# A change to a kernel

A Trainium2 kernel in raw Bass. Each change is traced through the code before it is run; then its result is given, and at the end why.

## The inputs

From the reference program:

~~~python
kernel_name = 'mk_xattn_ffn_d2_seqx_r4_6f47c1'
~~~

The reference program's inputs, by name, type and shape:

~~~text
x: float32 [16, 256, 512]
ctx_2048: float32 [16, 256, 512]
L0_xattn_Wi: float32 [1536, 16]
L0_xattn_bi: float32 [16]
L0_xattn_Wf: float32 [1536, 16]
L0_xattn_bf: float32 [16]
L0_xattn_ln_scale: float32 [512]
L0_ffn_gate_weight: float32 [32, 512]
L0_ffn_gate_up_proj: float32 [32, 384, 512]
L0_ffn_down_proj: float32 [32, 512, 192]
L0_ffn_merge_groups: int32 [32]
L0_ffn_dominant_experts: int32 [8]
L1_xattn_ssm_kernel: float32 [32, 512]
L1_xattn_D: float32 [32]
L1_ffn_gate_w: float32 [512, 7]
L1_ffn_expert_bias: float32 [7]
L1_ffn_shared_w1: float32 [1, 512, 512]
L1_ffn_shared_w2: float32 [1, 256, 512]
L1_ffn_routed_w1: float32 [7, 512, 512]
L1_ffn_routed_w2: float32 [7, 256, 512]
~~~

## The kernel

This version passes the check below. Parts that the changes do not touch are left out, as marked.

~~~python
import itertools
from contextlib import ExitStack
import concourse.bass as bass
from concourse import mybir
F32 = mybir.dt.float32
BF16 = mybir.dt.bfloat16
I32 = mybir.dt.int32
U32 = mybir.dt.uint32
F32R = mybir.dt.float32r
ALU = mybir.AluOpType
ACT = mybir.ActivationFunctionType
AX = mybir.AxisListType.X
P = 128
BANK = 512
class Queue:
    def __init__(self, engine, step):
        self.run, self.step, self.steps, self.passed = engine, step, 0, {}
    def wait_ge(self, sem, value):
        if value > self.passed.get(id(sem), 0):
            self.run.wait_ge(sem, value)
            self.passed[id(sem)] = value
    def settle(self, ins):
        ins.then_inc(self.step, 1)
        self.steps += 1
        self.wait_ge(self.step, self.steps)
class Banks:
    def __init__(self, filled, emptied):
        self.filled, self.emptied = filled, emptied
# ... lines 29 to 32 left out
    def at(self, *key):
        bank, n = self.place[key]
        return bank, self.filled[bank], self.emptied[bank], n
# ... lines 36 to 48 left out
def build_program(nc, io, shapes):
    B, S, D = shapes["x"]
    T = B * S
    KT = D // P
    NH = shapes["bi"][0]
    DH = D // NH
    NE, NG = shapes["gate_weight"][0], shapes["dominant"][0]
# ... lines 56 to 62 left out
    ST = S // P
# ... lines 64 to 70 left out
    PAIRS = NH // 2
# ... lines 72 to 74 left out
    with main:
        named = {}
        def signal(name):
            if name not in named:
                named[name] = main.enter_context(nc.semaphore(name))
            return named[name]
# ... lines 81 to 84 left out
        sp = Queue(nc.sync, signal("sp_step"))
        psum = main.enter_context(nc.psum_tensor("psum", [P, 8 * BANK], F32))
        bank_t = [psum[:, i * BANK:(i + 1) * BANK] for i in range(8)]
        banks = Banks([signal(f"bank{i}_filled") for i in range(8)], [signal(f"bank{i}_emptied") for i in range(8)])
# ... lines 89 to 94 left out
        def sbuf(ctx, name, shape, dt=F32):
            return ctx.enter_context(nc.sbuf_tensor(name, shape, dt))
        ident = sbuf(main, "ident", [P, P])
# ... lines 98 to 103 left out
        ident_made = signal("ident_made")
        dve.run.memset(minus_half[:, :], -0.5)
        dve.run.memset(ident[:, :], 0.0).then_inc(ident_zeroed, 1)
        pool.wait_ge(ident_zeroed, 1)
        pool.run.affine_select(out=ident[:, :], in_=ident[:, :], compare_op=ALU.not_equal,
                               fill=1.0, base=0, pattern=[[-1, P]], channel_multiplier=1).then_inc(ident_made, 1)
        pool.wait_ge(ident_made, 1)
        pe.wait_ge(ident_made, 1)
        ln_variance = signal("ln_variance")
        ln_inverse = signal("ln_inverse")
        norms = itertools.count(1)
        def norm_statistics(src, n, at=0):
# ... lines 116 to 122 left out
        def norm_inverse(n, nth, at=0):
# ... lines 124 to 130 left out
        with both:
# ... lines 132 to 218 left out
            def gate_up_high(b, half, jl):
# ... lines 220 to 224 left out
                act.run.copy(a_t[0][:, jl, :], th[jl % 2][:, :]).then_inc(act_high, 1)
            def gate_up_dve(b, half, jl):
# ... lines 227 to 232 left out
                dve.run.tensor_tensor(tj, tj, t5, ALU.mult).then_inc(emptied, 1)
                dve.wait_ge(emptied, n + 1)
            def share_dve(b, half, jl):
# ... lines 236 to 238 left out
                dve.run.scalar_tensor_tensor(tj, tj, 0.5, bank_t[bank][:, 0:S], ALU.mult, ALU.mult).then_inc(emptied, 1)
            def gate_low_dve(b, half, jl):
# ... lines 241 to 245 left out
                dve.run.tensor_tensor(a_t[1][:, jl, :], tj, a_t[0][:, jl, :].bitcast(F32), ALU.subtract).then_inc(act_low, 1)
            def down_pe(b, half, i):
# ... lines 248 to 250 left out
                for jl in range(JH):
                    pe.wait_ge(act_low, (half * B + b) * JH + jl + 1)
# ... lines 253 to 259 left out
            one = ExitStack()
            with one:
# ... lines 262 to 267 stand in the diff
                ln_s = sb1("ln_s", [P, D])
# ... lines 269 to 275 stand in the diff
                pick = sb1("pick", [P, 2, NI], BF16)
                zero = sb1("zero_f", [NH, S])
                XB = ST * D
                RAW = KT * 2 * FI
                x_all = sb1("x_all", [P, 3 * XB + RAW])
                x_t = [x_all[:, i * XB:(i + 1) * XB].rearrange("p (t d) -> p t d", t=ST) for i in range(4)]
                stages = [x_all[:, 3 * XB:3 * XB + RAW]]
                CB, VB, EB = KT * S, ST * NH * VW, 2 * 3 * P
                spare = sb1("operands", [P, 4 * CB + 2 * VB + 3 * EB + XB])
                c_t = [spare[:, i * CB:(i + 1) * CB].rearrange("p (k n) -> p k n", k=KT) for i in range(2)]
                q_t = [spare[:, (2 + i) * CB:(3 + i) * CB].rearrange("p (k n) -> p k n", k=KT) for i in range(2)]
                v_tok = [spare[:, 4 * CB + i * VB:4 * CB + (i + 1) * VB].rearrange("p (t h c) -> p t h c", t=ST, h=NH)
# ... lines 288 to 293 left out
                fg = sb1("fg", [NH, S])
                ig = sb1("ig", [NH, S])
                la = sb1("la", [NH, S])
                gm = sb1("gm", [GW, S])
                nm = sb1("nm", [NH, S])
                parts = sb1("parts", [GW, 3, S], BF16)
                mg = [sb1(f"mg{i}", [P, 2, S], BF16) for i in range(2)]
                h_t = sb1("h_t", [P, ST, NH, VW])
                us = sb1("us", [P, ST, NH, DH])
# ... lines 303 to 308 stand in the diff
                top = sb1("top", [P, ST, 8])
                nmx = sb1("nmx", [P, ST])
                ex = sb1("ex", [P, ST, NE])
                rep = sb1("rep", [P, ST, NE])
                ssum = sb1("ssum", [P, ST])
                ex3 = sb1("ex3", [P, ST, 3, NE], BF16)
                hs = hsq[:, :, :, :].rearrange("p t h c -> p (t h c)")
                n_if = 3 * KT * 2 * NH
                wif_raw = hs[:, 0:n_if].rearrange("p (c k n) -> p c k n", c=3, k=KT)
                wr_raw = hs[:, n_if:n_if + KT * NE].rearrange("p (k n) -> p k n", k=KT)
# ... lines 319 to 321 left out
                xp = [us[:, :, :, :].rearrange("p t h c -> p t (h c)"), hsq[:, :, :, :].rearrange("p t h c -> p t (h c)"), x_t[2]]
                xn3 = spare[:, 0:XB].rearrange("p (t d) -> p t d", t=ST)
                xn3_t = [spare[:, (1 + i) * XB:(2 + i) * XB].rearrange("p (k n) -> p k n", k=KT) for i in range(2)]
                stage2_loaded = [signal(f"stage2_loaded{i}") for i in range(len(stages2))]
# ... lines 326 to 331 stand in the diff
                    if b < 2:
                        sp.wait_ge(x_moved[b], 32 * len(range(b, B, 4)))
# ... lines 334 to 338 left out
                def fetch_partial(b):
                    sp.wait_ge(x_moved[b % 4], 32 * (b // 4 + 1))
                    if b < 2:
                        sp.wait_ge(xn_ready, B)
                    elif b == 2:
                        sp.wait_ge(x_moved[2], 32 * len(range(2, B, 4)))
# ... lines 345 to 349 left out
                c_loaded = signal("c_loaded")
# ... lines 351 to 357 left out
                setup_zeroed = signal("setup_zeroed")
                patterns_made = signal("patterns_made")
# ... lines 360 to 365 stand in the diff
                xn_ready = signal("xn_ready")
                xn3_ready = signal("xn3_ready")
# ... lines 368 to 372 left out
                decay_exp = signal("decay_exp")
                masked = signal("masked")
# ... lines 375 to 380 stand in the diff
                h_inverse = signal("h_inverse")
                xt_high = signal("xt_high")
# ... lines 383 to 406 stand in the diff
                    yield [("weighted", a, 7)]
                order = operands(0)
                for b in range(B + 2):
                    if b == B:
                        order.append(("fetch_weights", b))
                    for n, slot in enumerate(slots(b)):
                        for stage in slot:
                            if b == B + 1 and stage[0] == "down" and stage[2] == 0:
                                order += [("weights2", i) for i in range(GH)]
                            if 0 <= stage[1] < B:
                                order.append(stage)
                        if b < 2 and n % 2 and 3 * b + n // 2 < GH + JH // PER and n < 6:
                            order.append(("weights", 3 * b + n // 2))
# ... lines 420 to 426 stand in the diff
                    elif name == "weighted":
                        banks.plan((name, *at, b), 4)
                    elif name in ("router", "logits", "turn_shares"):
                        banks.plan((name, b), 7)
                    elif name == "gate_up":
                        banks.plan((name, b, 0, at[0]), 5 + (at[0] % 2 if b >= B - 2 else at[0] == 1))
# ... lines 433 to 438 left out
                def pair_filled(engine, n):
                    if n >= 0:
                        bank, filled, emptied, m = banks.at("weighted", n % PAIRS, n // PAIRS)
                        engine.wait_ge(filled, m + 1)
                def head_rows(h):
                    return slice(h % 4 * DH, (h % 4 + 1) * DH)
                def tensor_attention():
                    pe.wait_ge(setup_made, 1)
# ... lines 447 to 450 left out
                    def all_emptied(stage, b):
                        for t in range(ST):
                            bank, filled, emptied, n = banks.at(stage, b, t)
                            pe.wait_ge(emptied, n + 1)
# ... lines 455 to 466 left out
                    def decays(b, p, piece):
# ... lines 468 to 479 left out
                    for name, b, *at in order:
                        if name == "turn_query":
# ... lines 482 to 485 left out
                            pe.wait_ge(xq_ready, b + 1)
                            for k in range(KT):
# ... lines 488 to 510 stand in the diff
                            pe.wait_ge(emptied, n)
                            pe.wait_ge(norm_log, b + 1)
                            for t in range(ST):
                                ins = pe.run.transpose(bank_t[bank][:, t * NH:(t + 1) * NH], nm[:, t * P:(t + 1) * P],
                                                       ident[0:NH, 0:NH])
# ... lines 516 to 525 left out
                        elif name == "step":
# ... lines 527 to 534 left out
                            for piece in range(2):
                                if s > 0:
                                    scores(b, s - 1, piece)
                                if s < PAIRS:
                                    decays(b, s, piece)
                        elif name == "weighted":
# ... lines 541 to 547 stand in the diff
                            for j in range(2):
                                for st, blk, tt in ((0, 0, 0), (1, 2, 0), (1, 1, 1)):
                                    ins = pe.run.matmul(hv[:, st, j, :], c[:, j, blk * P:(blk + 1) * P],
                                                        v_tok[b % 2][:, tt, 2 * p + j, :], start=(blk != 1), stop=(blk != 2))
                            ins.then_inc(filled, 1)
                        elif name == "turn_x":
# ... lines 554 to 593 left out
                def scalar_attention():
                    act.wait_ge(router_loaded, 64)
                    act.run.copy(w_router[0][:, :, :], wr_raw[:, :, :]).then_inc(router_high, 1)
                    pieces = dict(weight_pieces(0, stages))
                    pieces2 = dict(weight_pieces(1, stages2))
                    for name, b, *at in order:
                        if name == "weights2":
# ... lines 601 to 604 left out
                            for src, parts_ in pieces2[b]:
                                act.run.copy(parts_[0], src).then_inc(weight_high, 1)
                        elif name == "weights":
                            act.wait_ge(stage_loaded[0], loaded_by(b, 1))
                            for src, parts_ in pieces[b]:
                                act.run.copy(parts_[0], src).then_inc(weight_high, 1)
                        elif name == "turn_query":
                            t = at[0]
                            bank, filled, emptied, n = banks.at(name, b, t)
# ... lines 614 to 626 stand in the diff
                            act.run.activation(la[:, :], la[:, :], ACT.Ln, bias=1.0).then_inc(decay_log, 1)
                        elif name == "norms":
# ... lines 629 to 633 left out
                        elif name == "rows":
                            bank, filled, emptied, n = banks.at(name, b)
                            act.wait_ge(filled, n + 1)
                            act.wait_ge(decay_made, 2 * PAIRS * (b - 1))
                            act.run.copy(mg[b % 2][:, :, :], bank_t[bank].rearrange("p (a n) -> p a n", a=2)).then_inc(emptied, 1)
# ... lines 639 to 644 left out
                        elif name == "weighted":
# ... lines 646 to 651 left out
                            act.run.copy(h_t[:, :, 2 * p:2 * p + 2, :],
                                         bank_t[bank][:, 0:ST * 2 * VW].rearrange("p (t h c) -> p t h c", t=ST, h=2)
                                         ).then_inc(emptied, 1)
                        elif name == "sums":
# ... lines 656 to 661 stand in the diff
                            bank, filled, emptied, n = banks.at(name, b, i)
                            act.wait_ge(filled, n + 1)
                            act.run.copy(xn_t1[0][:, :, i * P:(i + 1) * P],
                                         bank_t[bank].rearrange("p (k n) -> p k n", k=KT)).then_inc(xt_high, 1)
                        elif name == "router":
                            bank, filled, emptied, n = banks.at(name, b)
                            act.wait_ge(filled, n + 1)
                            act.run.copy(lgt_s[:, :], bank_t[bank][0:NE, 0:S]).then_inc(emptied, 1)
# ... lines 670 to 678 left out
                        elif name == "gate_up":
                            gate_up_act(b, 0, at[0])
                        elif name == "gate_low":
                            gate_up_high(b, 0, at[0])
                def vector_attention():
                    def per_head(a):
                        return a[:, :, :].unsqueeze(3).broadcast_to([P, ST, NH, DH])
# ... lines 686 to 702 stand in the diff
                        for c in range(3):
                            dve.run.tensor_copy(
                                row_of[:, a, c, :].rearrange("p (r n) -> p r n", n=DH)[:, :, c * NI:(c + 1) * NI],
                                ident_b[0:GW, lo:lo + NH].rearrange("p (i r) -> p r i", r=4))
                    dve.settle(dve.run.tensor_reduce(head_sum[:, :], ident_b[0:NH, 0:NH].rearrange("p (i r) -> p i r", r=4),
                                                     AX, ALU.add))
                    dve.run.tensor_copy(head_in[:, :], head_sum[:, :])
                    dve.wait_ge(gate_w_loaded, 64)
                    for lo in (0, NH):
                        at_ = 32 if lo else 0
                        dve.run.tensor_copy(w_if[:, 0, :, at_:at_ + NH], wif_raw[:, 0, :, lo:lo + NH])
                        ins = dve.run.tensor_tensor(w_if[:, 1, :, at_:at_ + NH], wif_raw[:, 1, :, lo:lo + NH],
                                                    wif_raw[:, 2, :, lo:lo + NH], ALU.add)
                    ins.then_inc(setup_made, 1)
                    dve.wait_ge(router_loaded, 64)
                    dve.settle(dve.run.tensor_copy(merge_f[:, :], merge_i[:, :]))
# ... lines 719 to 725 stand in the diff
                    dve.wait_ge(ssm_loaded, 32)
                    dve.settle(dve.run.memset(pad, 0.0))
# ... lines 728 to 730 left out
                    for name, b, *at in order:
                        x = x_t[b % 4]
                        if name == "weights2":
                            dve.wait_ge(stage2_loaded[b], loaded_by(b, len(stages2)))
                            for m, (src, parts_) in enumerate(pieces2[b]):
                                dve.wait_ge(weight_high, SPLITS + splits_before(b) + m + 1)
                                dve.run.tensor_tensor(parts_[1], src, parts_[0].bitcast(F32), ALU.subtract).then_inc(weight_low, 1)
                        elif name == "weights":
                            dve.wait_ge(stage_loaded[0], loaded_by(b, 1))
                            for m, (src, parts_) in enumerate(pieces[b]):
                                dve.wait_ge(weight_high, splits_before(b) + m + 1)
                                dve.run.tensor_tensor(parts_[1], src, parts_[0].bitcast(F32), ALU.subtract).then_inc(weight_low, 1)
# ... lines 743 to 745 left out
                        elif name == "apply_x":
                            dve.wait_ge(ln_inverse, norm_no["normalise_x", b])
                            if b:
                                bank, filled, emptied, n = banks.at("turn_query", b - 1, ST - 1)
                                dve.wait_ge(filled, n + 1)
                            for i in range(ST):
                                ins = dve.run.tensor_scalar(xq[:, i, :], x[:, i, :], mv[:, i, 0:1], rstd[:, i:i + 1],
                                                            ALU.subtract, ALU.mult)
                            ins.then_inc(xq_ready, 1)
                        elif name == "gates":
                            bank, filled, emptied, n = banks.at(name, b)
# ... lines 757 to 766 stand in the diff
                                for key in (("norms", b - 1), ("rows", b - 1)):
                                    bank, filled, emptied, n = banks.at(*key)
                                    dve.wait_ge(filled, n + 1)
                            dve.settle(dve.run.scalar_tensor_tensor(la[:, :], fg[:, :], 0.0, la[:, :], ALU.min, ALU.subtract))
                            dve.settle(dve.run.tensor_tensor_scan(fg[:, :], la[:, :], zero[:, :], 0.0, ALU.add, ALU.add))
                            dve.settle(dve.run.tensor_tensor(gm[0:NH, :], ig[:, :], fg[:, :], ALU.subtract))
                            dve.settle(dve.run.tensor_tensor_scan(gm[32:32 + NH, :], gm[0:NH, :], gm[0:NH, :], -3.0e38,
                                                                  ALU.max, ALU.max))
                            dve.run.scalar_tensor_tensor(nm[:, :], fg[:, :], -1.0, gm[32:32 + NH, :], ALU.mult,
                                                         ALU.subtract).then_inc(norm_log, 1)
# ... lines 777 to 785 left out
                        elif name == "step" and at[0] > 0:
# ... lines 787 to 790 left out
                            dve.run.scalar_tensor_tensor(c, psum[:, 2 * BANK:4 * BANK].rearrange("p (j c) -> p j c", j=2)[
                                :, :, 0:3 * P], float(DH) ** -0.5, c, ALU.mult, ALU.mult).then_inc(scored, 1)
# ... lines 793 to 803 left out
                        elif name == "spread":
                            dve.wait_ge(h_squared, b + 1)
                            dve.settle(dve.run.tensor_reduce(va[:, :, :], hsq[:, :, :, :], AX, ALU.add))
                            dve.run.scalar_tensor_tensor(va[:, :, :], va[:, :, :], 1.0 / DH, den[:, :, :], ALU.mult,
                                                         ALU.add).then_inc(h_summed, 1)
# ... lines 809 to 826 left out
                        elif name == "turn_x":
# ... lines 828 to 831 left out
                            dve.run.tensor_tensor(xn_t1[1][:, :, i * P:(i + 1) * P],
                                                  bank_t[bank].rearrange("p (k n) -> p k n", k=KT),
                                                  xn_t1[0][:, :, i * P:(i + 1) * P].bitcast(F32), ALU.subtract).then_inc(emptied, 1)
                        elif name == "logits":
# ... lines 836 to 839 left out
                            dve.run.tensor_tensor(lg[:, :, :], tv, nmx[:, :].unsqueeze(2).broadcast_to([P, ST, NE]),
                                                  ALU.subtract).then_inc(emptied, 1)
# ... lines 842 to 873 left out
                def gpsimd_attention():
# ... lines 875 to 879 left out
                    for name, b, *at in order:
                        if name == "normalise_x":
# ... lines 882 to 887 stand in the diff
                            diag = e_t[n % 3][:, :, 0:2 * P]
                            pool.run.affine_select(out=diag, in_=diag, compare_op=ALU.is_ge, fill=0.0, base=0,
                                                   pattern=[[0, 2], [0, 2], [1, P]], channel_multiplier=-1).then_inc(masked, 1)
                        elif name == "sums":
# ... lines 892 to 897 stand in the diff
                        elif name == "spread":
                            pool.wait_ge(h_summed, b + 1)
# ... lines 900 to 902 left out
                def sync_attention():
                    def load_batch(b):
# ... lines 905 to 909 left out
                        if b >= 2:
                            sp.wait_ge(score_made, 2 * PAIRS * (b - 1))
                        sp.run.dma_start(c_t[b % 2][:, :, :], ctr[:, :, b * S:(b + 1) * S]).then_inc(c_loaded, 16)
                    sp.run.dma_start(wif_raw[:, :, :, :], io["w_if"].rearrange("(c k p) n -> p c k n", p=P, c=3)
                                     ).then_inc(gate_w_loaded, 16)
                    sp.run.dma_start(b_if[0:NH, :], io["bi"].rearrange("(n a) -> n a", a=1)).then_inc(gate_w_loaded, 16)
                    sp.run.dma_start(b_if[32:32 + NH, :], io["bf"].rearrange("(n a) -> n a", a=1)).then_inc(gate_w_loaded, 16)
# ... lines 917 to 919 left out
                    for name, b, *at in order:
                        if name == "load":
                            load_batch(b)
                            if b == 0:
                                sp.run.dma_start(dom[:, :], io["dominant"].rearrange("(a n) -> a n", a=1)).then_inc(dom_loaded, 16)
                                sp.run.dma_start(wr_raw[:, :, :], io["gate_weight_t"].rearrange("(k p) n -> p k n", p=P)
                                                 ).then_inc(router_loaded, 16)
                                for c in range(3):
                                    sp.run.dma_start(merge_i[c * NE:(c + 1) * NE, :], io["merge"].rearrange("(n a) -> n a", a=1)
                                                     ).then_inc(router_loaded, 16)
                                sp.run.dma_start(lag0, io["ssm"][:, 0:8]).then_inc(ssm_loaded, 16)
                                sp.run.dma_start(dskip, io["skip"].rearrange("(n a) -> n a", a=1)).then_inc(ssm_loaded, 16)
# ... lines 932 to 937 stand in the diff
                        elif name == "fetch_weights":
                            bank, filled, emptied, n = banks.at("weighted", PAIRS - 1, B - 1)
# ... lines 940 to 989 left out
                def tensor_second():
                    pe.wait_ge(decay_exp, B * PAIRS)
                    pe.wait_ge(scored, B * PAIRS)
# ... lines 993 to 1042 left out
                def vector_second():
                    for name, b, *at in order2:
                        if name == "turn":
                            for i in range(ST):
# ... lines 1047 to 1049 left out
                                dve.run.tensor_tensor(xn_t2[b % 2][1][:, :, i * P:(i + 1) * P],
                                                      bank_t[bank].rearrange("p (k n) -> p k n", k=KT),
                                                      xn_t2[b % 2][0][:, :, i * P:(i + 1) * P].bitcast(F32),
                                                      ALU.subtract).then_inc(emptied, 1)
# ... lines 1054 to 1079 left out
                def sync_second():
# ... lines 1081 to 1095 left out
                    for i in range(4):
                        sp.wait_ge(x_moved[i], 32 * len(range(i, B, 4)))
                    for i in range(3):
                        sp.wait_ge(xp_moved[i], 32 * len(range(i, B, 3)))
                    for i in range(2):
                        sp.wait_ge(q3_stored[i], 16 * len(range(i, B, 2)))
# ... lines 1102 to 1126 left out
        with cc:
# ... lines 1128 to 1234 left out
            def scalar_convolution():
                def prepare(g):
# ... lines 1237 to 1247 left out
                    act.run.copy(qx[g % 2][:, :, :, HR:15], q[:, :, :, 0:HR - 1]).then_inc(windowed, 1)
                def copy_unit(n):
# ... lines 1250 to 1253 left out
                    act.run.copy(yx[n % 2][:, :, 0:12], y[:, :, 20:4 * HR]).then_inc(copied, 1)
                def normalise(r):
# ... lines 1256 to 1277 left out
            def vector_convolution():
                dve.run.memset(fill[:, :], 0.0).then_inc(fill_zeroed, 1)
                def near_terms(n):
# ... lines 1281 to 1290 left out
                    dve.run.tensor_tensor(window(f, 4, [[HR * HR, KB], [4 * HR, 2], [HR, 4]]),
                                          far.unsqueeze(2).broadcast_to([P, KB, 2, 4]),
                                          window(q, 4, [[16, KB], [4, 2], [1, 4]]), ALU.mult).then_inc(near_done, 1)
                def sum_terms(n):
# ... lines 1295 to 1298 left out
                    dve.run.tensor_reduce(q, terms[n % 2][:, :, :, :], AX, ALU.add).then_inc(summed, 1)
# ... lines 1300 to 1318 left out
                for turn in turns:
# ... lines 1320 to 1328 left out
                    elif kind == "logits":
                        dve.wait_ge(logits_made, n + 1)
                        dve.wait_ge(gate_loaded, 32)
                        dve.run.tensor_tensor(aff[:, n * BLK:(n + 1) * BLK, :],
                                              bank_t[set_of[turn] * KT][:, 0:BLK * ER].rearrange("p (t n) -> p t n", n=ER),
                                              eb[:, :].unsqueeze(1).broadcast_to([P, BLK, ER]), ALU.add).then_inc(logits_read, 1)
# ... lines 1335 to 1338 left out
            def gpsimd_convolution():
                def pair_products(g):
# ... lines 1341 to 1346 left out
                    pool.run.tensor_tensor(out[:, :, 4 * HR:NP_], k[:, :, 0:4], k[:, :, 4:8], ALU.mult).then_inc(multiplied, 1)
                def crossed_terms(n):
# ... lines 1349 to 1352 left out
                    pool.run.tensor_tensor(window(terms[n % 2][:, :, :, :], 5, [[HR * HR, KB], [HR, HR], [1, 3]]),
                                           window(yx[n % 2][:, :, :], 3, [[44, KB], [4, HR], [3, 3]]),
                                           window(qx[g % 2][:, n % 2, :, :], 5, [[16, KB], [1, HR], [1, 3]]),
                                           ALU.mult).then_inc(crossed, 1)
                def inverse(r):
# ... lines 1358 to 1360 left out
                    pool.run.tensor_tensor(less_mean[r % 2][:, :], less_mean[r % 2][:, :], row_rstd[r % 2][:, :], ALU.mult).then_inc(row_norm_inverse, 1)
# ... lines 1362 to 1372 left out
            def sync_convolution():
# ... lines 1374 to 1412 left out
                for n in range(N):
                    if n == 4:
                        fetch_queries(1)
                        sp.run.dma_start(gw[:, :, :], io["gate_w"].rearrange("(k p) n -> p k n", p=P)).then_inc(gate_loaded, 16)
                        sp.run.dma_start(eb[:, :], io["expert_bias"].rearrange("(a n) -> a n", a=1).broadcast_to([P, ER])
                                         ).then_inc(gate_loaded, 16)
                    if n == 8:
                        sp.wait_ge(fill_zeroed, 1)
                        sp.run.dma_start(rows_d[T:T + P, :], fill[:, :]).then_inc(fill_stored, 16)
                        sp.run.dma_start(io["out"][T:T + P, :], fill[:, 0:D]).then_inc(fill_stored, 16)
# ... lines 1423 to 1451 left out
        with dd:
# ... lines 1453 to 1747 left out
            def scalar_late():
# ... lines 1749 to 1752 left out
                def high(call, f, c0, w, read_by):
# ... lines 1754 to 1758 left out
                    act.run.copy(hidden_t[0][:, f, c0:c0 + w], pr[:, 0:w]).then_inc(hidden_high, 1)
                for name, *at in order:
                    if name == "turn":
                        bank, filled, emptied, n = banks.at(name, *at)
                        act.wait_ge(filled, n + 1)
                        act.run.copy(rows[:, at[0], :], bank_t[bank]).then_inc(emptied, 1)
                    elif name == "weights":
                        n, i = at
                        src, parts = piece_of(n, i)
# ... lines 1768 to 1774 left out
                        act.run.copy(parts[0], src).then_inc(expert_high, 1)
# ... lines 1776 to 1781 left out
                    elif name == "split":
# ... lines 1783 to 1790 left out
                        act.run.copy(xts[blk % 2][0][:, :, j * P:(j + 1) * P], turned(i)).then_inc(split_high, 1)
# ... lines 1792 to 1816 left out
            def vector_late():
# ... lines 1818 to 1829 left out
                def product_dve(call, f, w):
# ... lines 1831 to 1835 left out
                    dve.run.tensor_tensor(pr[:, 0:w], sg[f][:, 0:w], bank_t[bank][:, 0:w], ALU.mult).then_inc(emptied, 1)
                def low_dve(call, f, c0, w):
# ... lines 1838 to 1840 left out
                    dve.run.tensor_tensor(hidden_t[1][:, f, c0:c0 + w], pr[:, 0:w], hidden_t[0][:, f, c0:c0 + w].bitcast(F32),
                                          ALU.subtract).then_inc(hidden_low, 1)
                def decide(i):
                    bank, filled, emptied, n = banks.at("total", i)
                    dve.wait_ge(filled, n + 1)
                    dve.run.tensor_scalar(refused[:, :], bank_t[bank][0:Q, 0:1], float(CAP) - 0.5, float(1 << BITS[i]),
                                          ALU.is_lt, ALU.mult).then_inc(emptied, 1)
# ... lines 1848 to 1851 left out
                for name, *at in order:
                    if name == "weights":
                        n, i = at
                        src, parts = piece_of(n, i)
                        dve.wait_ge(expert_loaded, 32 * (n + 1))
                        dve.wait_ge(expert_high, n * PIECES + i + 1)
                        dve.run.tensor_tensor(parts[1], src, parts[0].bitcast(F32), ALU.subtract).then_inc(expert_low, 1)
# ... lines 1859 to 1945 left out
                    elif name == "hot":
# ... lines 1947 to 1956 left out
                        dve.run.tensor_tensor(hot_lo[c % 2][:, :, :], slot_b[:, 0, n].unsqueeze(2).broadcast_to(shape),
                                              col_lo[:, :].unsqueeze(1).broadcast_to(shape), ALU.is_equal).then_inc(hot_made, 1)
# ... lines 1959 to 1987 left out
                    elif name == "slot_turn":
# ... lines 1989 to 1993 left out
                        dve.run.tensor_tensor(xts[e % 2][1][:, :, i * P:i * P + n],
                                              bank_t[bank].rearrange("p (k n) -> p k n", k=KT)[:, :, 0:n],
                                              xts[e % 2][0][:, :, i * P:i * P + n].bitcast(F32), ALU.subtract).then_inc(emptied, 1)
# ... lines 1997 to 2000 left out
                    elif name == "routed":
# ... lines 2002 to 2008 left out
                        dve.run.tensor_scalar(yg[i][0:n, :], bank_t[bank][0:n, :], xg[e % SETS * NT + i][0:n, D + e:D + e + 1], None,
                                              ALU.mult).then_inc(emptied, 1)
# ... lines 2011 to 2102 left out
def kernel(**inputs):
# ... lines 2104 to 2107 left out
    B, S, D = a["x"].shape
    T = B * S
    NH = a["L0_xattn_bi"].shape[0]
    ctx = a["ctx_2048"].reshape(T, D)
    ctx_t = np.ascontiguousarray(ctx.T)
    CH = a["L1_xattn_ssm_kernel"].shape[0]
# ... lines 2114 to 2120 stand in the diff
        "gate_weight_t": np.ascontiguousarray(a["L0_ffn_gate_weight"].T),
        "gate_up_t": np.ascontiguousarray(a["L0_ffn_gate_up_proj"].transpose(0, 2, 1)),
        "down_t": np.ascontiguousarray(a["L0_ffn_down_proj"].transpose(0, 2, 1)),
# ... lines 2124 to 2131 left out
    io = {k: nc.dram_tensor("in_" + k, list(v.shape), mybir.dt.from_np(v.dtype), kind="ExternalInput").ap()
          for k, v in arrays.items()}
    io["out"] = nc.dram_tensor("out_x", [T + 128, D], F32, kind="ExternalOutput").ap()
# ... lines 2135 to 2140 left out
~~~

## The check

Each version is built for the chip and then run in the instruction-level simulator with its race detector on. The run must end, and the outputs must be finite and agree with the reference within bounds. A version can fail by a data race, a semaphore race, a deadlock, NaN or inf, wrong values, a read of memory that it has not written, or a refusal by the build. The simulator fills memory that was never written with NaN and refuses most reads of bytes that still belong to an earlier tile. The race detector takes semaphore waits and drains, with what follows from them, as order. Queue order serves between TensorE's matmuls and transposes, except in the row-tile case below; on another engine it does not order a compute instruction's write after an earlier compute instruction's read, whatever the distance. It also counts as data races, when nothing orders them, two engines on one PSUM bank and 32-partition quadrant, reads included; two matmuls from different row tiles of one tiling mode into one bank and quadrant; and two Pool instructions in which different Q7 cores both read or both write the same 16 partitions, the cores being counted from each operand's start partition. A wait on an engine's compute instruction covers its earlier compute instructions. Most reads of SBUF or PSUM bytes last written under another tensor's name are refused, padding included.

## Change 1, to the kernel above

~~~diff
--- before.py
+++ after.py
@@ -262,6 +262,7 @@
                 def sb1(name, shape, dt=F32):
                     return sbuf(one, name, shape, dt)
                 GW = 32 + NH
+                GROUP = 64
                 NI = NH // 4
                 w_if = sb1("w_if", [P, 2, KT, GW])
                 b_if = sb1("b_if", [GW, 1])
@@ -269,7 +270,6 @@
                 w_router = [sb1(f"w_router_{c}", [P, KT, NE], F32R) for c in "hl"]
                 merge_i = sb1("merge_i", [3 * NE, 1], I32)
                 merge_f = sb1("merge_f", [3 * NE, 1])
-                centring = sb1("centring", [P, P])
                 row_of = sb1("row_of", [GW, 2, 3, P], BF16)
                 head_sum = sb1("head_sum", [NH, NI])
                 head_in = sb1("head_in", [NH, NI], BF16)
@@ -303,6 +303,7 @@
                 hsq = sb1("hsq", [P, ST, NH, DH])
                 den = sb1("den", [P, ST, NH])
                 va = sb1("va", [P, ST, NH])
+                vm = sb1("vm", [P, ST, NH])
                 en_tok = [sb1(f"en_tok{i}", [P, ST, NH]) for i in range(2)]
                 lgt_s = sb1("lgt_s", [NE, S])
                 lg = sb1("lg", [P, ST, NE])
@@ -326,6 +327,9 @@
                 xl_loaded = [signal(f"xl_loaded{i}") for i in range(2)]
                 xp_moved = [signal(f"xp{i}_loaded_then_stored") for i in range(3)]
                 xr = io["x"].rearrange("(b t p) d -> b p t d", p=P, t=ST)
+                vr = io["ctx"].rearrange("(b t p) (h c) -> b p t h c", p=P, t=ST, h=NH)
+                def raw_values(b):
+                    return hsq if b else us
                 ctr = io["ctx_t"].rearrange("(k p) n -> p k n", p=P)
                 def fetch_normalised(b):
                     sp.wait_ge(xn2_stored, 16 * (b + 1))
@@ -360,6 +364,7 @@
                 group_ready = signal("group_ready")
                 router_high = signal("router_high")
                 setup_made = signal("setup_made")
+                router_split = signal("router_split")
                 pick_summed = signal("pick_summed")
                 pick_ready = signal("pick_ready")
                 xq_ready = signal("xq_ready")
@@ -375,6 +380,9 @@
                 score_made = signal("score_made")
                 scored = signal("scored")
                 den_ready = signal("den_ready")
+                values_loaded = signal("values_loaded")
+                values_summed = signal("values_summed")
+                values_ready = signal("values_ready")
                 h_squared = signal("h_squared")
                 h_scaled = signal("h_scaled")
                 h_summed = signal("h_summed")
@@ -383,24 +391,24 @@
                 logits_exp = signal("logits_exp")
                 shares_ready = signal("shares_ready")
                 def operands(b):
-                    return [("load", b), ("normalise_x", b), ("apply_x", b), ("turn_query", b, 0), ("turn_query", b, 1),
-                            ("values", b, 0), ("gates", b), ("values", b, 1), ("decays", b), ("parts", b), ("norms", b),
+                    return [("load", b), ("load_values", b), ("normalise_x", b), ("apply_x", b), ("turn_query", b, 0),
+                            ("turn_query", b, 1), ("gates", b), ("values", b), ("decays", b), ("parts", b), ("norms", b),
                             ("rows", b)]
                 def slots(b):
                     a, e, f, o = b, b - 1, b - 2, b + 1
                     yield [("step", a, 0), ("sums", e), ("gate_up", f, 0), ("turn_shares", f), ("load", o)]
                     yield [("step", a, 1), ("share", f, 0), ("spread", e), ("gate_low", f, 0), ("gate_up", f, 1),
                            ("share", f, 1)]
-                    yield [("step", a, 2), ("weighted", a, 0), ("normalise_x", o), ("gate_low", f, 1), ("gate_up", f, 2),
+                    yield [("step", a, 2), ("weighted", a, 0), ("load_values", o), ("normalise_x", o), ("gate_low", f, 1), ("gate_up", f, 2),
                            ("share", f, 2)]
                     yield [("step", a, 3), ("weighted", a, 1), ("apply_x", o), ("residual", e), ("gate_low", f, 2),
                            ("gate_up", f, 3), ("share", f, 3)]
                     yield [("step", a, 4), ("weighted", a, 2), ("statistics", e), ("turn_query", o, 0), ("gate_low", f, 3),
                            ("gate_up", f, 4), ("share", f, 4), ("turn_query", o, 1)]
-                    yield [("step", a, 5), ("weighted", a, 3), ("normalise", e), ("values", o, 0), ("gate_low", f, 4),
+                    yield [("step", a, 5), ("weighted", a, 3), ("normalise", e), ("gate_low", f, 4),
                            ("gate_up", f, 5), ("share", f, 5)]
                     yield [("step", a, 6), ("weighted", a, 4), ("turn_x", e, 0), ("turn_x", e, 1), ("gates", o)]
-                    yield [("step", a, 7), ("weighted", a, 5), ("gate_low", f, 5), ("values", o, 1), ("router", e),
+                    yield [("step", a, 7), ("weighted", a, 5), ("gate_low", f, 5), ("values", o), ("router", e),
                            ("decays", o), ("down", f, 0), ("parts", o)]
                     yield [("step", a, 8), ("norms", o), ("weighted", a, 6), ("logits", e), ("down", f, 1),
                            ("store_x2", f), ("rows", o), ("shares", e)]
@@ -420,7 +428,7 @@
                 order += [("weights2", GH + i) for i in range(JH // PER)]
                 norm_no = {}
                 for name, b, *at in order:
-                    if name in ("turn_query", "values", "turn_x"):
+                    if name in ("turn_query", "turn_x"):
                         banks.plan((name, b, at[0]), (7, 5)[at[0]] if name == "turn_x" else 6)
                     elif name in ("gates", "norms", "rows"):
                         banks.plan((name, b), 6)
@@ -488,23 +496,17 @@
                                 ins = pe.run.transpose(bank_t[bank][:, k * P:(k + 1) * P], xq[:, t, k * P:(k + 1) * P],
                                                        ident[:, :])
                             ins.then_inc(filled, 1)
-                        elif name == "values":
-                            t = at[0]
-                            bank, filled, emptied, n = banks.at(name, b, t)
-                            pe.wait_ge(emptied, n)
-                            pe.wait_ge(c_loaded, 16 * (b + 1))
-                            for k in range(KT):
-                                ins = pe.run.matmul(bank_t[bank][:, k * P:(k + 1) * P], c_t[b % 2][:, k, t * P:(t + 1) * P],
-                                                    centring[:, :], start=True, stop=True)
-                            ins.then_inc(filled, 1)
                         elif name == "gates":
                             bank, filled, emptied, n = banks.at(name, b)
                             pe.wait_ge(emptied, n)
                             all_emptied("turn_query", b)
+                            pe.wait_ge(c_loaded, 16 * (b + 1))
                             for k in range(2 * KT):
                                 src = q_t[b % 2] if k < KT else c_t[b % 2]
-                                ins = pe.run.matmul(bank_t[bank][0:GW, 0:S], w_if[:, k // KT, k % KT, :], src[:, k % KT, :],
-                                                    start=(k == 0), stop=(k == 2 * KT - 1))
+                                at_ = k % 2 * GROUP
+                                ins = pe.run.matmul(bank_t[bank][at_:at_ + GW, 0:S], w_if[:, k // KT, k % KT, :],
+                                                    src[:, k % KT, :], start=(k < 2), stop=(k >= 2 * KT - 2),
+                                                    tile_position=(0, at_))
                             ins.then_inc(filled, 1)
                         elif name == "norms":
                             bank, filled, emptied, n = banks.at(name, b)
@@ -541,7 +543,7 @@
                             p = at[0]
                             bank, filled, emptied, n = banks.at(name, p, b)
                             pe.wait_ge(emptied, n)
-                            all_emptied("values", b)
+                            pe.wait_ge(values_ready, b + 1)
                             pe.wait_ge(scored, b * PAIRS + p + 1)
                             hv = bank_t[bank][:, 0:ST * 2 * VW].rearrange("p (t h c) -> p t h c", t=ST, h=2)
                             c = e_t[(b * PAIRS + p) % 3]
@@ -614,13 +616,6 @@
                             act.wait_ge(filled, n + 1)
                             act.run.copy(q_t[b % 2][:, :, t * P:(t + 1) * P],
                                          bank_t[bank].rearrange("p (k n) -> p k n", k=KT)).then_inc(emptied, 1)
-                        elif name == "values":
-                            t = at[0]
-                            bank, filled, emptied, n = banks.at(name, b, t)
-                            act.wait_ge(filled, n + 1)
-                            pair_filled(act, (b - 1) * PAIRS - 1)
-                            act.run.copy(v_tok[b % 2][:, t, :, 0:DH], bank_t[bank].rearrange("p (h c) -> p h c", c=DH)
-                                         ).then_inc(emptied, 1)
                         elif name == "gates":
                             act.wait_ge(decay_abs, b + 1)
                             act.settle(act.run.activation(la[:, :], la[:, :], ACT.Exp, scale=-1.0))
@@ -656,6 +651,7 @@
                             bank, filled, emptied, n = banks.at("weighted", PAIRS - 1, b)
                             act.wait_ge(emptied, n + 1)
                             act.wait_ge(h_summed, b)
+                            act.wait_ge(values_ready, min(b + 2, B))
                             act.run.activation(hsq[:, :, :, :], h_t[:, :, :, 0:DH], ACT.Square).then_inc(h_squared, 1)
                         elif name == "turn_x":
                             i = at[0]
@@ -686,17 +682,11 @@
                     dve.run.memset(zero[:, :], 0.0)
                     dve.run.memset(gm[:, :], 0.0)
                     dve.run.memset(row_of[:, :, :, :], 0.0)
-                    dve.run.memset(centring[:, :], 0.0)
                     for v in v_tok:
                         dve.run.memset(v[:, :, :, DH:VW], 1.0)
                     dve.run.memset(w_if[:, :, :, :], 0.0)
                     dve.run.memset(ident_b[:, :], 0.0).then_inc(setup_zeroed, 1)
                     dve.wait_ge(setup_zeroed, 1)
-                    for i in range(P // DH):
-                        ins = dve.run.memset(centring[i * DH:(i + 1) * DH, i * DH:(i + 1) * DH], -1.0 / DH)
-                    dve.settle(ins)
-                    dve.wait_ge(ident_made, 1)
-                    dve.run.tensor_tensor(centring[:, :], centring[:, :], ident[:, :], ALU.add)
                     dve.wait_ge(patterns_made, 2)
                     for a in range(2):
                         lo = 32 if a == 0 else 0
@@ -719,7 +709,8 @@
                     dve.run.tensor_scalar(of_group[:, :, :], of_group[:, :, :], merge_f[:, 0:1], None,
                                           ALU.is_equal).then_inc(group_ready, 1)
                     dve.wait_ge(router_high, 1)
-                    dve.run.tensor_tensor(w_router[1][:, :, :], wr_raw[:, :, :], w_router[0][:, :, :].bitcast(F32), ALU.subtract)
+                    dve.run.tensor_tensor(w_router[1][:, :, :], wr_raw[:, :, :], w_router[0][:, :, :].bitcast(F32), ALU.subtract
+                                          ).then_inc(router_split, 1)
                     dve.wait_ge(pick_summed, 1)
                     dve.run.tensor_copy(pick[:, 0, :], bank_t[7][:, 0:NI])
                     dve.run.tensor_scalar(pick[:, 1, :], bank_t[7][:, 0:NI], -1.0, None, ALU.mult).then_inc(pick_ready, 1)
@@ -757,10 +748,17 @@
                             tb = bank_t[bank]
                             dve.wait_ge(filled, n + 1)
                             dve.run.tensor_scalar(fg[:, :], tb[32:32 + NH, 0:S], b_if[32:32 + NH, 0:1], None, ALU.add)
-                            dve.run.tensor_scalar(ig[:, :], tb[0:NH, 0:S], b_if[0:NH, 0:1], None, ALU.add).then_inc(emptied, 1)
+                            dve.settle(dve.run.tensor_scalar(ig[:, :], tb[0:NH, 0:S], b_if[0:NH, 0:1], None, ALU.add))
+                            dve.run.tensor_tensor(fg[:, :], fg[:, :], tb[GROUP + 32:GROUP + GW, 0:S], ALU.add)
+                            dve.run.tensor_tensor(ig[:, :], ig[:, :], tb[GROUP:GROUP + NH, 0:S], ALU.add).then_inc(emptied, 1)
                             dve.wait_ge(emptied, n + 1)
                             dve.run.scalar_tensor_tensor(la[:, :], fg[:, :], -1.0, fg[:, :], ALU.mult, ALU.max
                                                          ).then_inc(decay_abs, 1)
+                        elif name == "load_values":
+                            dve.wait_ge(values_loaded, 16 * (b + 1))
+                            dve.wait_ge(values_ready, b)
+                            dve.settle(dve.run.tensor_reduce(vm[:, :, :], raw_values(b)[:, :, :, :], AX, ALU.add))
+                            dve.run.tensor_scalar(vm[:, :, :], vm[:, :, :], 1.0 / DH, None, ALU.mult).then_inc(values_summed, 1)
                         elif name == "decays":
                             dve.wait_ge(decay_log, b + 1)
                             if b:
@@ -882,6 +880,12 @@
                             norm_inverse(ST, norm_no[name, b])
                         elif name == "statistics":
                             norm_inverse(ST, norm_no[name, b], ST)
+                        elif name == "values":
+                            pool.wait_ge(values_summed, b + 1)
+                            pair_filled(pool, (b - 1) * PAIRS - 1)
+                            pool.run.tensor_tensor(v_tok[b % 2][:, :, :, 0:DH], raw_values(b)[:, :, :, :],
+                                                   vm[:, :, :].unsqueeze(3).broadcast_to([P, ST, NH, DH]), ALU.subtract
+                                                   ).then_inc(values_ready, 1)
                         elif name == "step" and at[0] < PAIRS:
                             n = b * PAIRS + at[0]
                             pool.wait_ge(decay_exp, n + 1)
@@ -892,6 +896,7 @@
                             bank, filled, emptied, n = banks.at("weighted", PAIRS - 1, b)
                             pool.wait_ge(emptied, n + 1)
                             pool.wait_ge(gate_w_loaded, 64)
+                            pool.wait_ge(values_ready, 1)
                             pool.run.tensor_tensor(us[:, :, :, :], h_t[:, :, :, 0:DH],
                                                    ln_s[:, :].rearrange("p (h c) -> p h c", c=DH).unsqueeze(1).broadcast_to(
                                                        [P, ST, NH, DH]), ALU.mult).then_inc(h_scaled, 1)
@@ -932,6 +937,13 @@
                                 sp.wait_ge(ssm_padded, 1)
                                 sp.run.dma_start(kpad_d[:, P:P - 1 + L], io["ssm"][:, 1:L]).then_inc(kpad_stored, 16)
                                 sp.run.dma_start(kpad_d[:, 0:P], pad).then_inc(kpad_stored, 16)
+                        elif name == "load_values":
+                            if b == 1:
+                                sp.wait_ge(setup_made, 1)
+                                sp.wait_ge(router_split, 1)
+                            elif b:
+                                sp.wait_ge(h_summed, b - 1)
+                            sp.run.dma_start(raw_values(b)[:, :, :, :], vr[b]).then_inc(values_loaded, 16)
                         elif name == "weights":
                             sp.wait_ge(weight_low, splits_before(b))
                             load_weights(0, b, stages, stage_loaded)
@@ -2114,7 +2126,7 @@
     pairs = ctx_t.reshape(D // 128, 128, 2, B // 2, CH // 2, 2, S // CH)[:, ::-1].transpose(2, 4, 1, 5, 0, 3, 6)
     arrays = {
         "x": a["x"].reshape(T, D),
-        "ctx_t": ctx_t,
+        "ctx": ctx, "ctx_t": ctx_t,
         "ctx_pairs": np.concatenate([pairs, pairs[..., 0:4]], axis=-1).reshape(CH, 128, -1),
         "w_if": np.concatenate([a["L0_xattn_Wi"], a["L0_xattn_Wf"]], axis=1),
         "bi": a["L0_xattn_bi"], "bf": a["L0_xattn_bf"], "ln_scale": a["L0_xattn_ln_scale"],
~~~

### Trace

1. Hunks in order.
- `GROUP = 64` added; `centring` tile and its setup removed; `vm` [P, ST, NH] added.
- `vr` view of `io["ctx"]`; `raw_values(b)` is `us` for b=0, else `hsq`.
- New semaphores `router_split`, `values_loaded`, `values_summed`, `values_ready`.
- Order: new stage `load_values`; `values` becomes one stage and loses its bank 6 plan.
- PE: `values` matmuls removed; `gates` split over partitions 0 and 64 of bank 6, with a `c_loaded` wait; `weighted` waits `values_ready`.
- ACT: `values` copy removed; `sums` waits `values_ready`.
- DVE: `router_split` increment; two extra adds in `gates`; `load_values` reduce into `vm`.
- Pool: `values` writes `v_tok`; `sums` waits `values_ready >= 1`.
- SP: DMA of `vr[b]` into `raw_values(b)`; host adds `ctx`.

2. Shapes. Steps 0..8 and `weighted` 0..7 give PAIRS = 8, NH = 16, GW = 48. A bank viewed as `p (k n)` with n = P gives KT = 4, D = 512, DH = 32; ST = 2, S = 256.

3. `gates` matmuls, k = 0..7. Even k write partitions 0:48, odd k write 64:112. `start=(k < 2)` starts each group once; `stop=(k >= 6)` ends each once. The Trainium skill, PSUM page, states that a first matmul clears bits only on the quadrants it writes: 0-63 for the even group, 64-127 for the odd. The groups are independent. Both have row position 0, so no row-tile conflict, and the column position equals the output's start partition.

4. DVE `gates`. `fg` is written by the first `tensor_scalar`; the `settle` on the next instruction covers it, so both adds follow their writes. Each add has one PSUM input, starting at partition 96 (96:112) or 64 (64:80), and one SBUF input. `dve.wait_ge(emptied, n + 1)` precedes the read of `fg`. The sum of both groups plus bias equals the old eight-term sum. `c_loaded`, formerly reached through `values`, is now waited directly.

5. Arithmetic of values. The old centring gave value minus the mean over DH channels of a head. The new code reduces the last axis, scales by `1.0 / DH`, subtracts: same quantity.

6. `vm`. DVE writes for b after `values_ready >= b`, which is Pool's read for b-1. Pool reads after `values_summed >= b + 1`. The scale follows a `settle`. Ordered both ways.

7. `v_tok[b % 2]`. Pool keeps `pair_filled(pool, (b - 1) * PAIRS - 1)`: b=2 gives n=7, `weighted` (7, batch 0), the last PE reader. PE waits `values_ready >= b + 1`. For b = 0, 1, the DVE memset of columns DH:VW is disjoint from 0:DH. All Pool operands start at partition 0, so cores keep their own partitions.

8. `values_loaded`: can two DMAs be in flight on it? Load 0 is issued with no wait. Load 1 waits `setup_made >= 1` and `router_split >= 1`. Both increments come from DVE setup code, which runs before the `for name, b, *at in order` loop, hence before DVE's `dve.wait_ge(values_loaded, 16)`. Neither shows that load 0 has landed. Other SP waits between them: `load` 1 sits in slot 0 of b=0. Printed for it is only `if b >= 2: sp.wait_ge(score_made, ...)`; lines 905 to 909 are left out. `("weights", 0)` is inserted after slot n=1 with `sp.wait_ge(weight_low, splits_before(0))`, which counts the splits before the first piece and so names no DVE loop instruction. The `ssm_padded` wait belongs to `load` 0 and setup. So on the printed lines SP can issue load 1 while load 0 is outstanding, and the wait for 16 can be met by a mix of both. The Trainium skill, DMA page, warns of exactly this for two in-flight DMAs on one semaphore. Is DVE's wait itself ordered before load 1's issue? No printed line makes SP wait on any DVE instruction after that wait. The consequence: DVE's reduce of `us` is not tied to load 0 alone.

9. A count tested against the passing code: `c_loaded` is also one semaphore waited at `16 * (b + 1)`, and the printed part of `load_batch` guards only b >= 2. No guard for b = 1 is printed in `load_batch`, so lines 905 to 909 may carry a wait that also reaches step 8; this cannot be read, and it does not close step 8. The DVE side is unaffected: SP would need a wait covering DVE's `load_values` 0, which in `operands(0)` precedes `normalise_x` 0, `apply_x` 0 and everything later. Any unseen wait on a batch-0 product would cover it; none is printed.

10. Later loads. b=2 waits `h_summed >= 1`: DVE `spread` 0, in slot 1 of outer b=1, after DVE's `load_values` 1 wait in slot 2 of outer b=0. So load 1 has landed and the semaphore is quiet. In general load b follows `spread` b-2, which follows DVE's wait for load b-1. Only the pair 0 and 1 is exposed.

11. `hsq` reuse. Load 1 overwrites `wif_raw` and `wr_raw`. `setup_made` covers the DVE reads of `wif_raw`; `router_split` covers the DVE read of `wr_raw` and, through `router_high`, the ACT copy. The `pad`, `lag0` and `dskip` views are defined in lines 319 to 321, left out. Load b >= 2 against Pool's read of values b-1: `h_summed >= b-1` follows `h_squared` of b-2, whose ACT wait is `values_ready >= min(b, B)`, that is values b-1 done. ACT's Square of batch b waits values b+1, the reader of load b+1; load b+2 waits its `spread`. Last trip: b = B-1 waits B. Consistent.

12. `us` reuse. Pool `sums` 0 writes `us` after `values_ready >= 1`, which also covers the DVE reduce through `values_summed`. Whether `pad` lies in `us` or `hsq` is not printed.

13. Deadlock. ACT `sums` e=b-1 waits values b, issued in slot 7 of outer b-1, earlier in `order`. DVE `load_values` b+1 waits values b and `spread` b-1 through SP, both earlier. Every new wait points backwards in the common order.

14. Removed waits. DVE loses `dve.wait_ge(ident_made, 1)`; it read `ident` only for centring there, and `patterns_made` still guards `ident_b`. Bank 6 counts follow the plan. ACT's `pair_filled` moved to Pool.

15. Weighing. Steps 3 to 7 and 10 to 14 close on printed lines, apart from the unseen `pad` views. Step 8 stands: `values_loaded >= 16` can be met by load 0 or load 1, with nothing printed that orders load 1's increment after that wait. It is met in the first batch. The forecast is a semaphore race on `values_loaded`.

Verdict before the run: it fails with a semaphore race (chance of passing: 33 in 100).

### Result

The version failed with a semaphore race.

~~~text
SemaphoreRace: DVE (I-8594) waits for semaphore $175 values_loaded >= 16, which can be met by SP (I-12264) (incremented it to 16) and also by SP (I-12284) (incremented it to 32): on hardware the wait may pass after either.
~~~

## Trying a fix

Step 8 found this fault: DVE's `values_loaded >= 16` (I-8594) can be met by SP's load 0 (I-12264, to 16) or load 1 (I-12284, to 32). SP must see load 0 landed before issuing load 1; step 10 already orders the later loads.

~~~diff
--- before.py
+++ after.py
@@ -942,4 +942,5 @@
                                 sp.wait_ge(setup_made, 1)
                                 sp.wait_ge(router_split, 1)
+                                sp.wait_ge(values_loaded, 16)
                             elif b:
                                 sp.wait_ge(h_summed, b - 1)
~~~

Load 1 is now issued only after load 0's full 16, so its increments follow the ones that DVE's wait counts. SP waits on a DMA it has already issued, which adds no cycle. The main risk is a fault hidden so far: `pad` likely lies in `us` or `hsq`, and no printed line makes SP wait for its store before overwriting those tiles. That risk is moderate, so passing is more likely than not. Chance of passing: 77 in 100.

The patched version passed the check.

The run confirms that SP's `sp.wait_ge(values_loaded, 16)` before load 1 cures the fault in the simulator; the patched version was not run on a chip. It gives up only the overlap of loads 0 and 1 and keeps the whole change. `sp.wait_ge(values_summed, 1)` at the same place would also order them (not run). The forecast's `pad` risk was a guess at left-out lines; no fault showed there.

## Why change 1 failed

The deciding rule is in the Trainium skill, "DMA: Bandwidth & Descriptors": with two DMAs in flight on one semaphore, the later one's early completions can fill the count before the earlier one has landed.

Before the change there was no `values_loaded` stream: `v_tok` was filled from PE's centring matmuls over `c_t`, ordered by bank 6's counts.

A chip is exposed too: if the loads overlap, DVE can reduce a partly filled `us`. That page reports stale reads on trn2 from this pattern.

The trace in hindsight. Step 8 decided it, and step 10 rightly confined the exposure to loads 0 and 1.

The result settles the doubt of steps 8 and 9: no left-out SP wait, in `load_batch` or elsewhere, orders load 1 after DVE's wait or after load 0's landing. For b >= 2 what guards `c_loaded` is the `score_made` wait. Step 2 inferred the shapes. Step 8's reading of `splits_before(0)`, the `pad` views in steps 11 and 12, and `patterns_made` in step 14 rested on left-out lines. The patched version passed with no wait added for `pad`.

To carry over. When a change adds a stream of DMAs counted on one semaphore at `16 * (b + 1)`, check for every b, including specially handled first trips, that the issue of DMA b+1 follows the consumer's wait for DMA b or the landing of DMA b. Waits that only free the destination buffer may not give that order.
